# A change to a kernel

A Trainium2 kernel in Tile for eight cores. Each change is traced through the code before it is run; then its result is given, and at the end why.

## The kernel

This version passes the check below.

~~~python
from contextlib import ExitStack
import numpy as np
from concourse import bass, mybir
from concourse.libnrt import PhysicalAddress, get_dma_mask_from_physical, logical_to_physical_core_id
from concourse.masks import make_identity
F32 = mybir.dt.float32
BF16 = mybir.dt.bfloat16
ALU = mybir.AluOpType
ACT = mybir.ActivationFunctionType
AX = mybir.AxisListType
POOL = mybir.EngineType.Pool
P = 128
NT = 2
NE = 8
EPS = 1e-5
SCALE = float(1.0 / np.sqrt(8.0))
ORDER = """
wu:T wu:T wu:T wu:T wu:T wu:T wu:T wu:T wu:T wu:T wu:T wu:T bn1:D wkT_p:T wk4_:A bn0:D aggr1:D aggr0:D cT_p:T
ctxT_:D wqT_p:T lnln:A K_p1:T xc1:P lnexp:A xn_0:D xn_1:D wvT_p:T woC_p:T wq4_:A xnT_p0:T xc0:P xnT_0:D K_p0:T
K1:A xnT_p1:T tgexp:A xnT_1:D qb0:T q_p0:T tgA:D wvT_:A COLL:P V_p:T tgB:D K0:A qA0:D qb1:T q_p1:T qB0:A sqB0:T
qA1:A stB0:T tgC:D bos_:P V0:D sqA0:T qB1:D sqA1:T woCT_:A stA1:T mxB0:D mxA0:D mB0:T V1:A exB0:A sqB1:T mxA1:D
stA0:T mA0:T avB0:T exA0:A mxB1:D mA1:T exA1:A stB1:T mB1:T exB1:A rec_B0:D avA0:T avA1:T nrmB0:D avB1:T
rec_A0:D nrmA0:D rec_A1:D nrmA1:D oT_p0:T silutab:A ycb0:T ycb1:T oT_0:D yc_p0:T rec_B1:D nrmB1:D oT_p1:T yb1:T
oT_1:D x2c_0:A sqr0:A ycT_p0:T ve0:D yc_p1:T pw0:P y_p1:T ycT_0:A sh0:T rmx_0:D ua0:T ub0:T nm_0:D x2c_1:A
sqr1:A ycT_p1:T ssh0:A ha0:T ve1:D ycT_1:D sh1:T ua1:T rst_0:P th_0:A ash0:D den_0:D ha1:T sia0:A rmx_1:D
rc_0:D pw1:P rst_1:P ssh1:A hb1:T nm_1:D th_1:A ee_0:D rS_0:D sbi_0:D ash1:D den_1:D tps1:T top_0:D rc_1:D
sia1:A gate_0:D ee_1:D ub1:T aTs1:A aa0:D fac_0:P idf_0:P dga0:P rS_1:D sib1:A dns1:T sbi_1:D ab1:D yb0:T
y_p0:T top_1:D tpa0:T aTa0:A fac_1:P idf_1:D gate_1:D aa1:D dgb0:P hb0:T sib0:A dga1:D tps0:T aTs0:A ab0:D
dgb1:P tpa1:T aTa1:A tpb1:T tpb0:T aTb1:D dns0:T dna0:T aTb0:A dna1:T dnb1:T dnb0:T fin0:A fin1:D
""".split()
BANK = dict(
    wkT=0, cT=1, wqT=0, K1=1, wvT=2, woC=3, xnT0=0, K0=4, xnT1=5, q0=6, V=2, q1=5, sqB0=6, stB0=4, sqA0=0, sqA1=5,
    stA1=3, sqB1=6, stA0=2, oB0=4, stB1=5, oA0=2, oA1=3, oB1=5, oT0=2, yc0=4, yc1=6, oT1=5, y1=2, ycT0=4, sh0=4,
    ua0=5, ub0=3, ycT1=6, ha0=0, sh1=6, ua1=1, ha1=4, hb1=0, tps1=6, ub1=4, y0=6, tpa0=0, hb0=5, tps0=4, tpa1=4,
    tpb1=5, tpb0=3,
)
def input_shard_spec():
    return {
        "x": (("core_a", "core_b", "hbm"), None, None),
        "ctx_1024": (("core_a", "core_b", "hbm"), None, None),
    }
def kernel(tc, ins, outs):
    nc = tc.nc
    x, ctx, out = ins["x"], ins["ctx_1024"], outs[0]
    with (
        tc.sbuf_pool(name="const", bufs=1) as cp,
        tc.psum_pool(name="psum", bufs=1) as pp,
        tc.manual_schedule(),
        ExitStack() as stack,
    ):
        ps = {}
        def bank(name, shape, dtype=F32):
            ps[name] = pp.tile(shape, dtype, name="ps_" + name, tag=f"bank{BANK[name]}", bufs=1)
            return ps[name]
        def sb(name, shape, dtype=BF16):
            return cp.tile(shape, dtype, name=name)
        def per_tile(name, shape, dtype=BF16):
            return [sb(f"{name}{t}", shape, dtype) for t in range(NT)]
        def copy(eng, dst, src):
            (nc.scalar.copy if eng == "A" else nc.vector.tensor_copy)(dst, src)
        x_sb = sb("x_sb", [P, NT, 2, P])
        c_sb = sb("c_sb", [P, NT, P])
        w_q, w_k, w_v, w_o = (sb(n, [P, P]) for n in ("w_q", "w_k", "w_v", "w_o"))
        bq4 = sb("bq4", [1, 4 * 136])
        bvo, gg, eb = sb("bvo", [P, 2]), sb("gg", [P, 2]), sb("eb", [P, NE])
        swr = sb("swr", [P, 2 * P + NE])
        rw = sb("rw", [P, NE])
        w1, w2, w3 = (sb(n, [P, NE, P]) for n in ("w1", "w2", "w3"))
        sw2 = sb("sw2", [P, P])
        xr = x.rearrange("b s d -> (b s) d").rearrange("(t p) d -> p t d", p=P)
        cr = ctx.rearrange("b s d -> (b s) d").rearrange("(t p) d -> p t d", p=P)
        nc.sync.dma_start(out=x_sb[:, :, 1, :], in_=xr)
        nc.sync.dma_start(out=w_k[:], in_=ins["L0_xattn_Wk"][:, :])
        nc.sync.dma_start(out=c_sb[:], in_=cr)
        nc.sync.dma_start(out=w_q[:], in_=ins["L0_xattn_Wq"][:, :])
        nc.sync.dma_start(out=w_v[:], in_=ins["L0_xattn_Wv"][:, :])
        nc.sync.dma_start(out=w_o[:], in_=ins["L0_xattn_Wo"][:, :])
        nc.sync.dma_start(out=swr[:, 0:P], in_=ins["L0_ffn_sw1"][:, :])
        nc.sync.dma_start(out=swr[:, P:2 * P], in_=ins["L0_ffn_sw3"][:, :])
        nc.sync.dma_start(out=w1[:], in_=ins["L0_ffn_w1"].rearrange("e d h -> d e h"))
        nc.sync.dma_start(out=w3[:], in_=ins["L0_ffn_w3"].rearrange("e d h -> d e h"))
        nc.sync.dma_start(out=sw2[:], in_=ins["L0_ffn_sw2"][:, :])
        nc.sync.dma_start(out=w2[:], in_=ins["L0_ffn_w2"].rearrange("e d h -> d e h"))
        nc.scalar.preload_act_table_set("natural_log_exp_and_others")
        ident = sb("ident", [P, P])
        make_identity(nc, ident[:])
        gath = [sb(f"gath{t}", [P, 8, P]) for t in range(NT)]
        vbd = sb("vbd", [P, NT, 16, 2, 9])
        wk4 = sb("wk4", [P, 4 * 160])
        wq4 = sb("wq4", [P, 4 * 136])
        epsb = sb("epsb", [P, 1], F32)
        ones = sb("ones", [1, P])
        mhalf = sb("mhalf", [P, 1], F32)
        ci = sb("ci", [P, 2, P])
        nc.vector.memset(bq4[:], 0.0)
        nc.vector.memset(epsb[:], EPS)
        nc.vector.memset(ones[:], 1.0)
        nc.vector.memset(wk4[:], 0.0)
        nc.vector.memset(wq4[:], 0.0)
        nc.vector.tensor_scalar(ci[:, 0, :], ident[:], -1.0 / P, None, ALU.add)
        nc.vector.tensor_copy(ci[:, 1, :], ident[:])
        nc.vector.memset(gath[0][:].bitcast(F32), 0.0)
        nc.vector.memset(vbd[:], 0.0)
        def diag_q(ap):
            return ap.rearrange("p (i c) -> p i c", c=136)[:, :, 0:P].rearrange("p i (j e) -> p i j e", e=32)[:, :, :, 0:8]
        for i in range(4):
            nc.gpsimd.dma_start(
                out=diag_q(bq4[:])[:, i],
                in_=ins["L0_xattn_bq"][:].unsqueeze(0).rearrange("o (j i d) -> o i j d", i=4, d=8)[:, i])
        nc.gpsimd.dma_start(out=gg[:, 0:1], in_=ins["g_xattn"][:].partition_broadcast(P))
        nc.gpsimd.dma_start(out=gg[:, 1:2], in_=ins["g_ffn"][:].partition_broadcast(P))
        nc.gpsimd.dma_start(out=bvo[:, 0:1], in_=ins["L0_xattn_bv"][:].unsqueeze(1))
        nc.gpsimd.dma_start(out=bvo[:, 1:2], in_=ins["L0_xattn_bo"][:].unsqueeze(1))
        nc.gpsimd.dma_start(out=rw[:], in_=ins["L0_ffn_router_w"][:, :])
        nc.gpsimd.dma_start(out=eb[:], in_=ins["L0_ffn_expert_bias"][:].partition_broadcast(P))
        nc.gpsimd.memset(mhalf[:], -0.5)
        nc.gpsimd.memset(vbd[0:64, :, :, 0, 8:9], 1.0)
        nc.gpsimd.memset(vbd[64:128, :, :, 1, 8:9], 1.0)
        nc.gpsimd.memset(gath[1][:].bitcast(F32), 0.0)
        nc.gpsimd.tensor_scalar(swr[:, 2 * P:], rw[:], -0.5, None, ALU.mult)
        warm = pp.tile([P, P], F32, name="warm", tag="warm", bufs=1)
        cc = [None]
        wqT, wvT = sb("wqT", [P, P]), sb("wvT", [P, P])
        woCT = sb("woCT", [P, 2, P])
        ctxT = sb("ctxT", [P, NT, P])
        mv, rs = sb("mv", [P, NT, 2], F32), sb("rs", [P, NT], F32)
        tg, bos = sb("tg", [P, 2], F32), sb("bos", [P, 1])
        st6 = per_tile("st6", [P, 6], F32)
        xn, xnT = per_tile("xn", [P, P]), per_tile("xnT", [P, P])
        ktj, qt4 = per_tile("ktj", [P, 4, P]), per_tile("qt4", [P, 4, P])
        mneg = per_tile("mneg", [P, 2, 4, 2])
        pt = per_tile("pt", [P, 4, 4, 64])
        rec = per_tile("rec", [64, 2, 8, 2], F32)
        on, oT = per_tile("on", [64, 2, 16, 8]), per_tile("oT", [P, P])
        x2c, x2j, ycT = per_tile("x2c", [P, P]), per_tile("x2j", [P, P]), per_tile("ycT", [P, P])
        var, rs2, rst, fac, rS, S = (per_tile(n, [P, 1], F32) for n in ("var", "rs2", "rst", "fac", "rS", "S"))
        rmx, nm = per_tile("rmx", [P, 1], F32), per_tile("nm", [P, 1], F32)
        th, den, rc, ee, sbi, top, gate = (
            per_tile(n, [P, NE], F32) for n in ("th", "den", "rc", "ee", "sbi", "top", "gate"))
        idf, dgt = per_tile("idf", [P, P]), per_tile("dgt", [P, NE, P])
        sil, act, actT = (per_tile(n, [P, NE + 1, P]) for n in ("sil", "act", "actT"))
        osb = per_tile("osb", [P, P])
        one = {}
        two = {}
        def stage(table):
            def deco(f):
                table[f.__name__] = f
                return f
            return deco
        def transpose_to(name, srcs, shape):
            b = bank(name, shape, BF16)
            for k, s in enumerate(srcs):
                nc.tensor.transpose(b[:, k] if len(shape) == 3 else b[:], s, ident[:])
        @stage(one)
        def COLL(e):
            cc[0] = stack.enter_context(
                tc.collective(replica_groups=[list(range(8))], shared_outs=[g[:] for g in gath], sems=NT))
        @stage(one)
        def wu(e):
            nc.tensor.matmul(warm[:], lhsT=ident[:], rhs=ident[:], start=True, stop=True)
        @stage(one)
        def wkT_p(e):
            transpose_to("wkT", [w_k[:]], [P, P])
        @stage(one)
        def wk4_(e):
            copy(e, wk4[:].rearrange("p (j c) -> p j c", c=160)[:, :, 0:32], ps["wkT"][:].rearrange("p (j c) -> p j c", c=32))
        @stage(one)
        def wqT_p(e):
            transpose_to("wqT", [w_q[:]], [P, P])
        @stage(one)
        def wq4_(e):
            copy(e, diag_q(wq4[:]), ps["wqT"][:].rearrange("p (j i d) -> p i j d", i=4, d=8))
        @stage(one)
        def cT_p(e):
            transpose_to("cT", [c_sb[:, t, :] for t in range(NT)], [P, NT, P])
        @stage(one)
        def ctxT_(e):
            copy(e, ctxT[:], ps["cT"][:])
        @stage(one)
        def wvT_p(e):
            transpose_to("wvT", [w_v[:]], [P, P])
        @stage(one)
        def wvT_(e):
            copy(e, wvT[:], ps["wvT"][:])
        @stage(one)
        def woC_p(e):
            b = bank("woC", [P, 2, P])
            nc.tensor.matmul(b[:], lhsT=w_o[:], rhs=ci[:], start=True, stop=True)
        @stage(one)
        def woCT_(e):
            if e == "A":
                nc.scalar.activation(woCT[:], ps["woC"][:], ACT.Copy, scale=tg[:, 0:1])
            else:
                nc.vector.tensor_scalar(woCT[:], ps["woC"][:], tg[:, 0:1], None, ALU.mult)
        @stage(one)
        def bos_(e):
            nc.gpsimd.tensor_scalar(bos[:], bvo[:, 1:2], tg[:, 0:1], None, ALU.mult)
        @stage(one)
        def V_p(e):
            b = bank("V", [P, NT, P])
            for t in range(NT):
                nc.tensor.matmul(b[:, t, :], lhsT=ctxT[:, t, :], rhs=wvT[:], start=True, stop=False)
                nc.tensor.matmul(b[:, t, :], lhsT=bvo[:, 0:1].to_broadcast([P, P]), rhs=ident[:], start=False, stop=True)
        @stage(two)
        def V(b, e):
            sl = slice(64 * b, 64 * b + 64)
            copy(e, vbd[sl, :, :, b, 0:8], ps["V"][sl].rearrange("p t (h d) -> p t h d", d=8))
        @stage(one)
        def lnln(e):
            nc.scalar.activation(rs[:], mv[:, :, 1], ACT.Ln, bias=epsb[:])
        @stage(one)
        def lnexp(e):
            nc.scalar.activation(rs[:], rs[:], ACT.Exp, scale=-0.5)
        @stage(one)
        def tgexp(e):
            nc.scalar.activation(tg[:], gg[:], ACT.Exp, scale=2.0)
        @stage(one)
        def tgA(e):
            nc.vector.tensor_scalar(tg[:], tg[:], 1.0, None, ALU.add)
        @stage(one)
        def tgB(e):
            nc.vector.reciprocal(tg[:], tg[:])
        @stage(one)
        def tgC(e):
            nc.vector.tensor_scalar(tg[:], tg[:], -2.0, 1.0, ALU.mult, ALU.add)
        @stage(one)
        def silutab(e):
            nc.scalar.preload_act_table_set("silu_and_others")
        @stage(two)
        def bn(t, e):
            nc.vector.bn_stats(st6[t][:], x_sb[:, t, 1, :])
        @stage(two)
        def aggr(t, e):
            nc.vector.bn_aggr(mv[:, t, :], st6[t][:])
        @stage(two)
        def xn_(t, e):
            nc.vector.tensor_scalar(xn[t][:], x_sb[:, t, 1, :], mv[:, t, 0:1], rs[:, t:t + 1], ALU.subtract, ALU.mult)
        @stage(two)
        def xc(t, e):
            (nc.gpsimd if e == "P" else nc.vector).tensor_scalar(
                x_sb[:, t, 0, :], x_sb[:, t, 1, :], mv[:, t, 0:1], None, ALU.subtract)
        @stage(two)
        def xnT_p(t, e):
            transpose_to(f"xnT{t}", [xn[t][:]], [P, P])
        @stage(two)
        def xnT_(t, e):
            copy(e, xnT[t][:], ps[f"xnT{t}"][:])
        @stage(two)
        def K_p(t, e):
            b = bank(f"K{t}", [P, 4, P])
            for j in range(4):
                nc.tensor.matmul(b[:, j, :], lhsT=wk4[:, P * j:P * j + P], rhs=ctxT[:, t, :], start=True, stop=True)
        @stage(two)
        def K(t, e):
            copy(e, ktj[t][:], ps[f"K{t}"][:])
        @stage(two)
        def qb(t, e):
            b = bank(f"q{t}", [P, 4, P])
            for i in range(4):
                nc.tensor.matmul(b[:, i, :], lhsT=bq4[:, P * i:P * i + P], rhs=ones[:], start=(i == 0), stop=False)
        @stage(two)
        def q_p(t, e):
            for i in range(4):
                nc.tensor.matmul(ps[f"q{t}"][:, i, :], lhsT=wq4[:, P * i:P * i + P], rhs=xnT[t][:], start=False, stop=(i == 3))
        @stage(two)
        def qA(t, e):
            copy(e, qt4[t][:, 0:2], ps[f"q{t}"][:, 0:2])
        @stage(two)
        def qB(t, e):
            copy(e, qt4[t][:, 2:4], ps[f"q{t}"][:, 2:4])
        def half(h, name):
            f = half.__dict__["f_" + name]
            two[name + "AB"[h]] = lambda t, e: f(h, t, e)
        def per_half(f):
            for h in range(2):
                two[f.__name__ + "AB"[h]] = (lambda h: lambda t, e: f("AB"[h], h, t, e))(h)
        @per_half
        def sq(n, h, t, e):
            b = bank(f"sq{n}{t}", [P, 4, 2, 64])
            for i in range(4):
                for k in range(2):
                    s = slice(64 * k, 64 * k + 64)
                    nc.tensor.matmul(b[s, i], lhsT=qt4[t][:, i, s], rhs=ktj[t][:, 2 * h:2 * h + 2, s], start=True, stop=True)
        @per_half
        def mx(n, h, t, e):
            nc.vector.tensor_reduce(mneg[t][:, h], ps[f"sq{n}{t}"][:], axis=AX.X, op=ALU.max, negate=True)
        @per_half
        def st(n, h, t, e):
            b = bank(f"st{n}{t}", [P, 2, 4, 64])
            for j in range(2):
                for k in range(2):
                    s = slice(64 * k, 64 * k + 64)
                    nc.tensor.matmul(b[s, j], lhsT=ktj[t][:, 2 * h + j, s], rhs=qt4[t][:, :, s], start=(j == 0), stop=False)
        @per_half
        def m(n, h, t, e):
            for j in range(2):
                for i in range(4):
                    for k in range(2):
                        s = slice(64 * k, 64 * k + 64)
                        nc.tensor.matmul(
                            ps[f"st{n}{t}"][s, j, i, :], lhsT=mneg[t][:, h, i, j:j + 1].to_broadcast([P, 64]),
                            rhs=ident[:, s], start=False, stop=(j == 1 and i == 3))
        @per_half
        def ex(n, h, t, e):
            nc.scalar.activation(pt[t][:, 2 * h:2 * h + 2], ps[f"st{n}{t}"][:], ACT.Exp, scale=SCALE)
        @per_half
        def av(n, h, t, e):
            b = bank(f"o{n}{t}", [64, 8, 2, 9])
            for k in range(8):
                nc.tensor.matmul(b[:, k], lhsT=pt[t][:, 2 * h + k // 4, k % 4, :], rhs=vbd[:, t, 8 * h + k], start=True, stop=True)
        @per_half
        def rec_(n, h, t, e):
            nc.vector.reciprocal(rec[t][:, h], ps[f"o{n}{t}"][:, :, :, 8])
        @per_half
        def nrm(n, h, t, e):
            nc.vector.tensor_tensor(
                on[t][:, :, 8 * h:8 * h + 8, :].rearrange("p b h d -> p h b d"), ps[f"o{n}{t}"][:, :, :, 0:8],
                rec[t][:, h].unsqueeze(3).to_broadcast([64, 8, 2, 8]), ALU.mult)
        @stage(two)
        def oT_p(t, e):
            b = bank(f"oT{t}", [P, 2, 64], BF16)
            for k in range(2):
                nc.tensor.transpose(b[:, k, :], on[t][:, k].rearrange("p h d -> p (h d)"), ident[0:64, 0:64])
        @stage(two)
        def oT_(t, e):
            copy(e, oT[t][:], ps[f"oT{t}"][:].rearrange("p b q -> p (b q)"))
        def y_start(name, k, t):
            b = bank(f"{name}{t}", [P, P])
            nc.tensor.matmul(b[:], lhsT=ident[:], rhs=x_sb[:, t, k, :], start=True, stop=False)
            nc.tensor.matmul(b[:], lhsT=bos[:].to_broadcast([P, P]), rhs=ci[:, k, :], start=False, stop=False)
        def y_add(name, k, t):
            nc.tensor.matmul(ps[f"{name}{t}"][:], lhsT=oT[t][:], rhs=woCT[:, k, :], start=False, stop=(k == 0))
        @stage(two)
        def ycb(t, e):
            y_start("yc", 0, t)
        @stage(two)
        def yb(t, e):
            y_start("y", 1, t)
        @stage(two)
        def yc_p(t, e):
            y_add("yc", 0, t)
        @stage(two)
        def y_p(t, e):
            y_add("y", 1, t)
        @stage(two)
        def x2c_(t, e):
            copy(e, x2c[t][:], ps[f"yc{t}"][:])
        @stage(two)
        def sqr(t, e):
            if e == "A":
                nc.scalar.activation(x2j[t][:], x2c[t][:], ACT.Square, scale=float(1 / np.sqrt(P)), accum_out=var[t][:])
            else:
                nc.vector.scalar_tensor_tensor(x2j[t][:], x2c[t][:], 1.0 / P, x2c[t][:], ALU.mult, ALU.mult, accum_out=var[t][:])
        @stage(two)
        def ve(t, e):
            nc.vector.tensor_scalar(var[t][:], var[t][:], EPS, None, ALU.add)
        @stage(two)
        def pw(t, e):
            nc.gpsimd.tensor_tensor(rs2[t][:], var[t][:], mhalf[:], ALU.pow)
        @stage(two)
        def rst_(t, e):
            (nc.gpsimd if e == "P" else nc.vector).tensor_tensor(rst[t][:], rs2[t][:], tg[:, 1:2], ALU.mult)
        @stage(two)
        def ycT_p(t, e):
            transpose_to(f"ycT{t}", [x2c[t][:]], [P, P])
        @stage(two)
        def ycT_(t, e):
            copy(e, ycT[t][:], ps[f"ycT{t}"][:])
        @stage(two)
        def sh(t, e):
            b = bank(f"sh{t}", [P, 2 * P + NE])
            nc.tensor.matmul(b[:], lhsT=ycT[t][:], rhs=swr[:], start=True, stop=True)
        @stage(two)
        def rmx_(t, e):
            nc.vector.tensor_reduce(rmx[t][:], ps[f"sh{t}"][:, 2 * P:], axis=AX.X, op=ALU.min)
        @stage(two)
        def nm_(t, e):
            nc.vector.tensor_scalar(nm[t][:], rmx[t][:], rs2[t][:], -1.0, ALU.mult, ALU.mult)
        @stage(two)
        def th_(t, e):
            nc.scalar.activation(th[t][:], ps[f"sh{t}"][:, 2 * P:], ACT.Tanh, scale=rs2[t][:], bias=nm[t][:])
        @stage(two)
        def den_(t, e):
            nc.vector.tensor_scalar(den[t][:], th[t][:], 1.0, None, ALU.add)
        @stage(two)
        def rc_(t, e):
            nc.vector.reciprocal(rc[t][:], den[t][:])
        @stage(two)
        def ee_(t, e):
            nc.vector.tensor_scalar(ee[t][:], rc[t][:], -0.5, 0.0, ALU.add, ALU.add, accum_out=S[t][:])
        @stage(two)
        def sbi_(t, e):
            nc.vector.scalar_tensor_tensor(sbi[t][:], eb[:], S[t][:], ee[t][:], ALU.mult, ALU.add)
        @stage(two)
        def top_(t, e):
            nc.vector.max(top[t][:], sbi[t][:])
        @stage(two)
        def rS_(t, e):
            nc.vector.reciprocal(rS[t][:], S[t][:])
        @stage(two)
        def fac_(t, e):
            (nc.gpsimd if e == "P" else nc.vector).tensor_tensor(fac[t][:], rS[t][:], rst[t][:], ALU.mult)
        @stage(two)
        def idf_(t, e):
            (nc.gpsimd if e == "P" else nc.vector).tensor_scalar(idf[t][:], ident[:], fac[t][:], None, ALU.mult)
        @stage(two)
        def gate_(t, e):
            nc.vector.scalar_tensor_tensor(gate[t][:], sbi[t][:], top[t][:, 1:2], ee[t][:], ALU.is_ge, ALU.mult)
        @stage(two)
        def ssh(t, e):
            nc.scalar.activation(sil[t][:, NE, :], ps[f"sh{t}"][:, 0:P], ACT.Silu, scale=rs2[t][:])
        @stage(two)
        def ash(t, e):
            nc.vector.scalar_tensor_tensor(act[t][:, NE, :], ps[f"sh{t}"][:, P:2 * P], rst[t][:], sil[t][:, NE, :], ALU.mult, ALU.mult)
        @stage(two)
        def tps(t, e):
            transpose_to(f"tps{t}", [act[t][:, NE, :]], [P, P])
        @stage(two)
        def aTs(t, e):
            copy(e, actT[t][:, NE, :], ps[f"tps{t}"][:])
        def down(t, w, k, last):
            nc.tensor.matmul(ps[f"y{t}"][:], lhsT=actT[t][:, k, :], rhs=w, start=False, stop=last)
        @stage(two)
        def dns(t, e):
            down(t, sw2[:], NE, False)
        def per_q(f):
            for q in range(2):
                two[f.__name__ + "ab"[q]] = (lambda q: lambda t, e: f("ab"[q], slice(4 * q, 4 * q + 4), t, e))(q)
        @per_q
        def h(n, q, t, e):
            b = bank(f"h{n}{t}", [P, 4, P])
            nc.tensor.matmul(b[:], lhsT=ycT[t][:], rhs=w1[:, q, :], start=True, stop=True)
        @per_q
        def u(n, q, t, e):
            b = bank(f"u{n}{t}", [P, 4, P])
            nc.tensor.matmul(b[:], lhsT=ycT[t][:], rhs=w3[:, q, :], start=True, stop=True)
        @per_q
        def si(n, q, t, e):
            nc.scalar.activation(sil[t][:, q, :], ps[f"h{n}{t}"][:], ACT.Silu, scale=rs2[t][:])
        @per_q
        def a(n, q, t, e):
            nc.vector.tensor_tensor(act[t][:, q, :], sil[t][:, q, :], ps[f"u{n}{t}"][:], ALU.mult)
        @per_q
        def dg(n, q, t, e):
            if e == "P":
                nc.gpsimd.tensor_tensor(
                    dgt[t][:, q, :], idf[t][:].unsqueeze(1).to_broadcast([P, 4, P]),
                    gate[t][:, q].unsqueeze(2).to_broadcast([P, 4, P]), ALU.mult)
            else:
                for k in range(q.start, q.stop):
                    nc.vector.tensor_scalar(dgt[t][:, k, :], idf[t][:], gate[t][:, k:k + 1], None, ALU.mult)
        @per_q
        def tp(n, q, t, e):
            b = bank(f"tp{n}{t}", [P, 4, P])
            for k in range(4):
                nc.tensor.matmul(b[:, k, :], lhsT=act[t][:, q.start + k, :], rhs=dgt[t][:, q.start + k, :], start=True, stop=True)
        @per_q
        def aT(n, q, t, e):
            copy(e, actT[t][:, q, :], ps[f"tp{n}{t}"][:])
        @per_q
        def dn(n, q, t, e):
            for k in range(q.start, q.stop):
                down(t, w2[:, k, :], k, k == NE - 1)
        @stage(two)
        def fin(t, e):
            copy(e, osb[t][:], ps[f"y{t}"][:])
        for item in ORDER:
            name, eng = item.split(":")
            if name in one:
                one[name](eng)
            else:
                two[name[:-1]](int(name[-1]), eng)
        cc = cc[0]
        for arm in tc.SwitchCoreId([POOL], n=512):
            rank = arm.logical % 8
            root = logical_to_physical_core_id(arm.logical - rank, arm.node_id_4)
            dst = PhysicalAddress.from_phys(root, node_id=arm.node_id_4)
            mask = get_dma_mask_from_physical(int(arm) % 128, root)
            if rank:
                for t in range(NT):
                    cc.remote_dma(
                        gath[t][:, rank, :], osb[t][:], remote_sem=cc.sems[t],
                        pid=dst.pnc, routing_id=dst.rid, dma_engine_mask=mask)
            else:
                cc.wait_entry_barrier(synchronizes=[g[:] for g in gath])
                tot = 0
                for r in range(1, 8):
                    src = logical_to_physical_core_id(arm.logical + r, arm.node_id_4)
                    tot += bin(get_dma_mask_from_physical(src, int(arm) % 128)).count("1")
                for t in range(NT):
                    cc.wait_inc(cc.sems[t], tot, acquire=[gath[t][:]])
        stack.close()
        outr = out.rearrange("b s d -> (b s) d").rearrange("(r t p) d -> t p r d", t=NT, p=P)
        nc.sync.dma_start(out=outr[0][:, 0, :], in_=osb[0][:])
        nc.sync.dma_start(out=outr[0][:, 1:8, :], in_=gath[0][:, 1:8, :])
        nc.sync.dma_start(out=outr[1][:, 0, :], in_=osb[1][:])
        nc.sync.dma_start(out=outr[1][:, 1:8, :], in_=gath[1][:, 1:8, :])
~~~

## The check

Each version is built for the chip and then run in the instruction-level simulator with its race detector on. The run must end, and the outputs must be finite and agree with the reference within bounds. A version can fail by a data race, a semaphore race, a deadlock, NaN or inf, wrong values, a read of memory that it has not written, or a refusal by the build. The simulator fills memory that was never written with NaN and refuses most reads of bytes that still belong to an earlier tile. Tile gives a tile its slot at its first write; tiles of one tag take their slots in the order in which the code first writes them, while other ready work may be reordered; a deadlock over slots is found when the kernel is built. The race detector takes semaphore waits and drains, with what follows from them, as order. Queue order serves between TensorE's matmuls and transposes, except in the row-tile case below; on another engine it does not order a compute instruction's write after an earlier compute instruction's read, whatever the distance. It also counts as data races, when nothing orders them, two engines on one PSUM bank and 32-partition quadrant, reads included; two matmuls from different row tiles of one tiling mode into one bank and quadrant; and two Pool instructions in which different Q7 cores both read or both write the same 16 partitions, the cores being counted from each operand's start partition. A wait on an engine's compute instruction covers its earlier compute instructions. Most reads of SBUF or PSUM bytes last written under another tensor's name are refused, padding included.

## Change 1, to the kernel above

~~~diff
--- before.py
+++ after.py
@@ -15,24 +15,25 @@
 EPS = 1e-5
 SCALE = float(1.0 / np.sqrt(8.0))
 ORDER = """
-wu:T wu:T wu:T wu:T wu:T wu:T wu:T wu:T wu:T wu:T wu:T wu:T bn1:D wkT_p:T wk4_:A bn0:D aggr1:D aggr0:D cT_p:T
-ctxT_:D wqT_p:T lnln:A K_p1:T xc1:P lnexp:A xn_0:D xn_1:D wvT_p:T woC_p:T wq4_:A xnT_p0:T xc0:P xnT_0:D K_p0:T
-K1:A xnT_p1:T tgexp:A xnT_1:D qb0:T q_p0:T tgA:D wvT_:A COLL:P V_p:T tgB:D K0:A qA0:D qb1:T q_p1:T qB0:A sqB0:T
-qA1:A stB0:T tgC:D bos_:P V0:D sqA0:T qB1:D sqA1:T woCT_:A stA1:T mxB0:D mxA0:D mB0:T V1:A exB0:A sqB1:T mxA1:D
-stA0:T mA0:T avB0:T exA0:A mxB1:D mA1:T exA1:A stB1:T mB1:T exB1:A rec_B0:D avA0:T avA1:T nrmB0:D avB1:T
-rec_A0:D nrmA0:D rec_A1:D nrmA1:D oT_p0:T silutab:A ycb0:T ycb1:T oT_0:D yc_p0:T rec_B1:D nrmB1:D oT_p1:T yb1:T
-oT_1:D x2c_0:A sqr0:A ycT_p0:T ve0:D yc_p1:T pw0:P y_p1:T ycT_0:A sh0:T rmx_0:D ua0:T ub0:T nm_0:D x2c_1:A
-sqr1:A ycT_p1:T ssh0:A ha0:T ve1:D ycT_1:D sh1:T ua1:T rst_0:P th_0:A ash0:D den_0:D ha1:T sia0:A rmx_1:D
-rc_0:D pw1:P rst_1:P ssh1:A hb1:T nm_1:D th_1:A ee_0:D rS_0:D sbi_0:D ash1:D den_1:D tps1:T top_0:D rc_1:D
-sia1:A gate_0:D ee_1:D ub1:T aTs1:A aa0:D fac_0:P idf_0:P dga0:P rS_1:D sib1:A dns1:T sbi_1:D ab1:D yb0:T
-y_p0:T top_1:D tpa0:T aTa0:A fac_1:P idf_1:D gate_1:D aa1:D dgb0:P hb0:T sib0:A dga1:D tps0:T aTs0:A ab0:D
-dgb1:P tpa1:T aTa1:A tpb1:T tpb0:T aTb1:D dns0:T dna0:T aTb0:A dna1:T dnb1:T dnb0:T fin0:A fin1:D
+wu:T wu:T wu:T wu:T wu:T wu:T wu:T wu:T wkT_p:T bn1:D bn0:D wk4_:A aggr1:D wu:T wu:T cT_p:T aggr0:D lnln:A
+lnexp:A xc0:D ctxT_:D wqT_p:T wu:T K_p1:T xn_0:D xnT_p0:T wq4_:A K_p0:T K1:A xn_1:D xnT_p1:T bq4c:D xnT_0:D
+qb0:T tgexp:A q_p0:T K0:D xc1:P wvT_p:T COLL:P qb1:T woC_p:T xnT_1:A q_p1:T tgA:D wvT_:D V_p:T qB0:A swrs:P
+tgB:D tgC:D bos_:P qA0:A sqA0:T sqB0:T qB1:A V0:A qA1:D stA1:T sqB1:T mxA0:D sqA1:T mxB0:D woCT_:A stA0:T mA0:T
+mxA1:D stB0:T V1:A exA0:A mB0:T mxB1:D stB1:T mA1:T avA0:T exB0:A exA1:A mB1:T exB1:A avB0:T rec_A0:D nrmA0:D
+ycb1:T rec_B0:D nrmB0:D yb1:T ycb0:T avA1:T rec_A1:D avB1:T oT_p0:T silutab:A rec_B1:D oT_0:D wu:T wu:T yc_p0:T
+nrmB1:D nrmA1:D x2c_0:D wu:T oT_p1:T oT_1:D ycT_p0:T wu:T y_p1:T yc_p1:T ycT_0:D sh0:T ha0:T hb0:T sqr0:A ve0:D
+pw0:P rmx_0:D nm_0:D x2c_1:A sqr1:A ssh0:A th_0:A ycT_p1:T ve1:D ua0:T rst_0:P ycT_1:D wu:T sh1:T pw1:P ash0:D
+ua1:T sib0:A tps0:T den_0:D rmx_1:D rc_0:D rst_1:P nm_1:D wu:T hb1:T ee_0:D rS_0:D ssh1:A sbi_0:D ash1:D th_1:A
+den_1:D sia0:A fac_0:P top_0:D rc_1:D wu:T wu:T ub0:T gate_0:D ee_1:D aa0:D aTs0:A ub1:T idf_0:P dga0:P sbi_1:D
+ha1:T rS_1:D sib1:A ab1:D wu:T yb0:T sia1:A fac_1:P idf_1:D y_p0:T wu:T tpa0:T top_1:D gate_1:D dgb0:P aa1:D
+tps1:T aTs1:A wu:T wu:T dns1:T dga1:P aTa0:A dns0:T wu:T dna0:T ab0:D wu:T wu:T tpb0:T dgb1:D aTb0:A tpa1:T
+aTa1:D tpb1:T aTb1:A dnb0:T fin0:D dna1:T dnb1:T fin1:A
 """.split()
 BANK = dict(
-    wkT=0, cT=1, wqT=0, K1=1, wvT=2, woC=3, xnT0=0, K0=4, xnT1=5, q0=6, V=2, q1=5, sqB0=6, stB0=4, sqA0=0, sqA1=5,
-    stA1=3, sqB1=6, stA0=2, oB0=4, stB1=5, oA0=2, oA1=3, oB1=5, oT0=2, yc0=4, yc1=6, oT1=5, y1=2, ycT0=4, sh0=4,
-    ua0=5, ub0=3, ycT1=6, ha0=0, sh1=6, ua1=1, ha1=4, hb1=0, tps1=6, ub1=4, y0=6, tpa0=0, hb0=5, tps0=4, tpa1=4,
-    tpb1=5, tpb0=3,
+    wkT=0, cT=1, wqT=0, K1=1, xnT0=2, K0=0, xnT1=3, q0=4, wvT=1, q1=2, woC=5, V=1, sqA0=4, sqB0=0, stA1=2, sqB1=3,
+    sqA1=6, stA0=4, stB0=0, stB1=1, oA0=4, oB0=0, yc1=3, y1=6, yc0=2, oA1=5, oB1=1, oT0=0, oT1=5, ycT0=2, sh0=2,
+    ha0=5, hb0=1, ycT1=3, ua0=0, sh1=3, ua1=4, tps0=2, hb1=1, ub0=3, ub1=5, ha1=2, y0=1, tpa0=0, tps1=2, tpb0=3,
+    tpa1=4, tpb1=0,
 )
 def input_shard_spec():
     return {
@@ -61,7 +62,7 @@
         x_sb = sb("x_sb", [P, NT, 2, P])
         c_sb = sb("c_sb", [P, NT, P])
         w_q, w_k, w_v, w_o = (sb(n, [P, P]) for n in ("w_q", "w_k", "w_v", "w_o"))
-        bq4 = sb("bq4", [1, 4 * 136])
+        bq, bq4 = sb("bq", [1, P]), sb("bq4", [1, 4 * 136])
         bvo, gg, eb = sb("bvo", [P, 2]), sb("gg", [P, 2]), sb("eb", [P, NE])
         swr = sb("swr", [P, 2 * P + NE])
         rw = sb("rw", [P, NE])
@@ -69,10 +70,16 @@
         sw2 = sb("sw2", [P, P])
         xr = x.rearrange("b s d -> (b s) d").rearrange("(t p) d -> p t d", p=P)
         cr = ctx.rearrange("b s d -> (b s) d").rearrange("(t p) d -> p t d", p=P)
+        def diag_q(ap):
+            return ap.rearrange("p (i c) -> p i c", c=136)[:, :, 0:P].rearrange("p i (j e) -> p i j e", e=32)[:, :, :, 0:8]
+        nc.vector.memset(bq4[:], 0.0)
         nc.sync.dma_start(out=x_sb[:, :, 1, :], in_=xr)
         nc.sync.dma_start(out=w_k[:], in_=ins["L0_xattn_Wk"][:, :])
         nc.sync.dma_start(out=c_sb[:], in_=cr)
         nc.sync.dma_start(out=w_q[:], in_=ins["L0_xattn_Wq"][:, :])
+        nc.sync.dma_start(out=bq[:], in_=ins["L0_xattn_bq"][:].unsqueeze(0))
+        nc.sync.dma_start(out=gg[:, 0:1], in_=ins["g_xattn"][:].partition_broadcast(P))
+        nc.sync.dma_start(out=gg[:, 1:2], in_=ins["g_ffn"][:].partition_broadcast(P))
         nc.sync.dma_start(out=w_v[:], in_=ins["L0_xattn_Wv"][:, :])
         nc.sync.dma_start(out=w_o[:], in_=ins["L0_xattn_Wo"][:, :])
         nc.sync.dma_start(out=swr[:, 0:P], in_=ins["L0_ffn_sw1"][:, :])
@@ -84,7 +91,7 @@
         nc.scalar.preload_act_table_set("natural_log_exp_and_others")
         ident = sb("ident", [P, P])
         make_identity(nc, ident[:])
-        gath = [sb(f"gath{t}", [P, 8, P]) for t in range(NT)]
+        gath = [nc.dram_tensor(f"gath{t}", [8, P, P], BF16) for t in range(NT)]
         vbd = sb("vbd", [P, NT, 16, 2, 9])
         wk4 = sb("wk4", [P, 4 * 160])
         wq4 = sb("wq4", [P, 4 * 136])
@@ -92,23 +99,13 @@
         ones = sb("ones", [1, P])
         mhalf = sb("mhalf", [P, 1], F32)
         ci = sb("ci", [P, 2, P])
-        nc.vector.memset(bq4[:], 0.0)
         nc.vector.memset(epsb[:], EPS)
         nc.vector.memset(ones[:], 1.0)
         nc.vector.memset(wk4[:], 0.0)
         nc.vector.memset(wq4[:], 0.0)
         nc.vector.tensor_scalar(ci[:, 0, :], ident[:], -1.0 / P, None, ALU.add)
         nc.vector.tensor_copy(ci[:, 1, :], ident[:])
-        nc.vector.memset(gath[0][:].bitcast(F32), 0.0)
         nc.vector.memset(vbd[:], 0.0)
-        def diag_q(ap):
-            return ap.rearrange("p (i c) -> p i c", c=136)[:, :, 0:P].rearrange("p i (j e) -> p i j e", e=32)[:, :, :, 0:8]
-        for i in range(4):
-            nc.gpsimd.dma_start(
-                out=diag_q(bq4[:])[:, i],
-                in_=ins["L0_xattn_bq"][:].unsqueeze(0).rearrange("o (j i d) -> o i j d", i=4, d=8)[:, i])
-        nc.gpsimd.dma_start(out=gg[:, 0:1], in_=ins["g_xattn"][:].partition_broadcast(P))
-        nc.gpsimd.dma_start(out=gg[:, 1:2], in_=ins["g_ffn"][:].partition_broadcast(P))
         nc.gpsimd.dma_start(out=bvo[:, 0:1], in_=ins["L0_xattn_bv"][:].unsqueeze(1))
         nc.gpsimd.dma_start(out=bvo[:, 1:2], in_=ins["L0_xattn_bo"][:].unsqueeze(1))
         nc.gpsimd.dma_start(out=rw[:], in_=ins["L0_ffn_router_w"][:, :])
@@ -116,9 +113,7 @@
         nc.gpsimd.memset(mhalf[:], -0.5)
         nc.gpsimd.memset(vbd[0:64, :, :, 0, 8:9], 1.0)
         nc.gpsimd.memset(vbd[64:128, :, :, 1, 8:9], 1.0)
-        nc.gpsimd.memset(gath[1][:].bitcast(F32), 0.0)
-        nc.gpsimd.tensor_scalar(swr[:, 2 * P:], rw[:], -0.5, None, ALU.mult)
-        warm = pp.tile([P, P], F32, name="warm", tag="warm", bufs=1)
+        warm = pp.tile([P, 2, P], F32, name="warm", tag="warm", bufs=1)
         cc = [None]
         wqT, wvT = sb("wqT", [P, P]), sb("wvT", [P, P])
         woCT = sb("woCT", [P, 2, P])
@@ -154,10 +149,16 @@
         @stage(one)
         def COLL(e):
             cc[0] = stack.enter_context(
-                tc.collective(replica_groups=[list(range(8))], shared_outs=[g[:] for g in gath], sems=NT))
+                tc.collective(replica_groups=[list(range(8))], shared_outs=[g[:, :, :] for g in gath], sems=NT))
         @stage(one)
         def wu(e):
-            nc.tensor.matmul(warm[:], lhsT=ident[:], rhs=ident[:], start=True, stop=True)
+            nc.tensor.matmul(warm[:], lhsT=ident[:], rhs=ident[:].unsqueeze(1).to_broadcast([P, 2, P]), start=True, stop=True)
+        @stage(one)
+        def bq4c(e):
+            (nc.gpsimd if e == "P" else nc.vector).tensor_copy(diag_q(bq4[:]), bq[:].rearrange("p (j i d) -> p i j d", i=4, d=8))
+        @stage(one)
+        def swrs(e):
+            nc.gpsimd.tensor_scalar(swr[:, 2 * P:], rw[:], -0.5, None, ALU.mult)
         @stage(one)
         def wkT_p(e):
             transpose_to("wkT", [w_k[:]], [P, P])
@@ -479,19 +480,18 @@
             if rank:
                 for t in range(NT):
                     cc.remote_dma(
-                        gath[t][:, rank, :], osb[t][:], remote_sem=cc.sems[t],
+                        gath[t][rank, :, :], osb[t][:], remote_sem=cc.sems[t],
                         pid=dst.pnc, routing_id=dst.rid, dma_engine_mask=mask)
             else:
-                cc.wait_entry_barrier(synchronizes=[g[:] for g in gath])
+                cc.wait_entry_barrier(synchronizes=[g[:, :, :] for g in gath])
                 tot = 0
                 for r in range(1, 8):
                     src = logical_to_physical_core_id(arm.logical + r, arm.node_id_4)
                     tot += bin(get_dma_mask_from_physical(src, int(arm) % 128)).count("1")
                 for t in range(NT):
-                    cc.wait_inc(cc.sems[t], tot, acquire=[gath[t][:]])
+                    cc.wait_inc(cc.sems[t], tot, acquire=[gath[t][:, :, :]])
         stack.close()
-        outr = out.rearrange("b s d -> (b s) d").rearrange("(r t p) d -> t p r d", t=NT, p=P)
-        nc.sync.dma_start(out=outr[0][:, 0, :], in_=osb[0][:])
-        nc.sync.dma_start(out=outr[0][:, 1:8, :], in_=gath[0][:, 1:8, :])
-        nc.sync.dma_start(out=outr[1][:, 0, :], in_=osb[1][:])
-        nc.sync.dma_start(out=outr[1][:, 1:8, :], in_=gath[1][:, 1:8, :])
+        outr = out.rearrange("b s d -> (b s) d").rearrange("(r t p) d -> t r p d", t=NT, p=P)
+        for t in range(NT):
+            nc.sync.dma_start(out=outr[t][0], in_=osb[t][:])
+            nc.sync.dma_start(out=outr[t][1:8], in_=gath[t][1:8, :, :])
~~~

### Trace

1. The diff, hunk by hunk.
 - `ORDER` is rewritten: more `wu` fillers, new items `bq4c` and `swrs`, many engine choices changed. `BANK` is remapped over tags bank0 to bank6.
 - `bq` [1,128] is added. `diag_q` and the `bq4` memset move up. `bq` and `gg` load through `nc.sync`.
 - `gath` becomes two DRAM tensors [8,128,128]; both of its memsets and the four `bq4` DMAs go.
 - `warm` becomes [P,2,P], and `wu` writes 256 columns.
 - `swr[:, 2P:]` is filled by stage `swrs`.
 - The collective, `remote_dma`, `wait_entry_barrier` and `wait_inc` index `gath` row-first.
 - The output DMAs use `t r p d`.

2. PSUM space. Tags bank0 to bank6 make seven banks. `warm` holds 2*128*4 = 1024 bytes, padded to one bank. The total is eight, which is the number present. A 256-column fp32 output stays inside its bank.

3. Does any tile open a bank before the previous tile's last reader is listed? Every tag has one buffer, so this could deadlock.
 - bank0: wkT (`wk4_`), wqT (`wq4_`), K0 (`K0:D`), sqB0 (`mxB0`), stB0 (`exB0`), oB0 (`nrmB0`), oT0 (`oT_0`), ua0 (`aa0`), tpa0 (`aTa0`), tpb1. Each reader is listed before the next opener.
 - bank1: cT, K1, wvT, V (`V0`, `V1` before `stB1`), stB1 (`exB1` before `avB1`), oB1 (`nrmB1` before `hb0`), hb0 (`sib0` before `hb1`), hb1 (`sib1` before `yb0`), y0.
 - bank2: xnT0, q1 (`qB1`, `qA1` before `stA1`), stA1 (`exA1` before `ycb0`), yc0 (`x2c_0` before `ycT_p0`), ycT0, sh0 (`rmx_0`, `ssh0`, `th_0`, `ash0` before `tps0`), tps0 (`aTs0` before `ha1`), ha1 (`sia1` before `tps1`).

4. The remaining banks.
 - bank3: xnT1 (`xnT_1:A` before `sqB1`), sqB1 (`mxB1` before `ycb1`), yc1 (`x2c_1` before `ycT_p1`), ycT1, sh1 (`th_1` is the last reader, before `ub0`), ub0 (`ab0` before `tpb0`).
 - bank4: q0, sqA0, stA0, oA0 (`nrmA0` before `ua1`), ua1 (`aa1` before `tpa1`).
 - bank5: woC (`woCT_` before `avA1`), oA1 (`nrmA1` before `oT_p1`), oT1, ha0 (`sia0` before `ub1`), ub1.
 - bank6: sqA1 (`mxA1` before `yb1`), then y1 to the end.
 With every reader earlier in one linear list, no slot cycle forms.

5. Does every producer precede its consumer in `ORDER`?
 - First trips: both `aggr1` and `aggr0` precede `lnln`, which reads `mv[:, :, 1]` for both tiles; `lnexp` precedes `xn_0`.
 - Middle: `mxA0` precedes `mA0`; `V1` precedes `avA0`; `woCT_` and `oT_0` precede `yc_p0`; `bos_` precedes `ycb1`.
 - Last: `fac_1:P` precedes `idf_1:D`; `dgb0:P` precedes `tpb0`; `dgb1:D` precedes `tpb1`; `aTb1` precedes `dnb1`.
 The `y` groups start in `yb`, and `dnb` carries `k == NE - 1` last for both tiles. That closes.

6. Could a new group lose its partial sum to a `start` in the same bank? The Trainium skill's PSUM page says a first matmul clears bits over the whole bank and the quadrants written. stA1 stays open in bank2 from `stA1` to `mA1`, and nothing else opens bank2 between. y1 is alone in bank6. y0 keeps bank1 from `yb0` on. `wu` writes only `warm`.

7. `bq4c`: `bq` is loaded by `nc.sync.dma_start(out=bq[:], ...)`, and `bq4` is zeroed first. The copy maps element (j,i,d) to 136i+32j+d, the address the four removed DMAs used. At i=3, j=3, d=7 that is 511, inside the columns `qb` reads. It runs on VectorE, one partition, three free dimensions, and is listed before `qb0`.

8. `swrs` writes `swr[:, 256:264]` on Pool from `rw`, ahead of `sh0`, and both operands are SBUF. Moving `gg` and `bq` to the sync queue forbids a cast; the Trainium skill's DMA page allows casting only from GpSimd. Were those inputs fp32, the build would object. The input dtypes are not printed; most of the other weights and `x` already go by sync into BF16 tiles, so one dtype throughout is the natural reading.

9. `gath` on the root. Each sender r writes `gath[t][rank, :, :]`, [128,128], from `osb[t]`; shapes agree. Rows 1 to 7 come from seven ranks with disjoint destinations. The counting is untouched: `tot` sums mask bits, and `cc.wait_inc(cc.sems[t], tot, acquire=[gath[t][:, :, :]])` precedes the output read. HBM is a legal remote target. Row 0 is never written and never read, since the read is `gath[t][1:8, :, :]`.

10. `gath` on ranks 1 to 7. The final DMAs run outside the `SwitchCoreId` arms, so these cores also read `gath[t][1:8]`. Before, the memsets gave zeros; now no line writes those bytes on a non-root core. Does that fail? With never-written memory filled with NaN, what the final DMAs would copy into seven-eighths of each non-root `out` is NaN. The old version left zeros there, which disagree with the reference, and passed, so those cores' outputs cannot be what is compared. No arithmetic takes the bytes: a plain DMA moves them from DRAM to DRAM. Whether the simulator objects to a DMA copy of unwritten DRAM on such a core is not shown, so this stays the largest doubt.

11. Output layout. `outr[t]` is now [r,p,d]; `outr[t][0]` is [128,128] to match `osb[t]`, and `outr[t][1:8]` is [7,128,128] to match `gath[t][1:8]`. The row index is (r t p), as before. Destinations of the four DMAs are disjoint.

12. Weighing. Banks, group flags, operand legality and the `bq4` mapping close. The root's `gath` read is closed by `wait_inc` with `acquire`. The riskiest new access is the non-root read of unwritten DRAM, which would appear as NaN or as an unwritten read if those cores count. Since their results were already not the reference, the forecast is a narrow pass.

Verdict before the run: it passes the check (chance of passing: 60 in 100).

### Result

The version produced NaN or inf.

~~~text
concourse.bass_interp.WorkerFailure: Worker process crashed during simulation: 7 (exit code 1)
Worker 7 raised bass_rust.NonfiniteError: gath0 has 114688 nan elements, 100%
~~~

## Trying a fix

Step 10 found this fault: worker 7, a non-root core, reads `gath0` rows 1 to 7 unwritten, and 7*128*128 is the reported 114688, 100% NaN. `gath1` has the same gap. Both need a finite fill on every core before `COLL`, replacing the removed memsets.

~~~diff
--- before.py
+++ after.py
@@ -107,4 +107,8 @@
         nc.vector.tensor_copy(ci[:, 1, :], ident[:])
         nc.vector.memset(vbd[:], 0.0)
+        gz = sb("gz", [P, 7, P])
+        nc.vector.memset(gz[:], 0.0)
+        for t in range(NT):
+            nc.sync.dma_start(out=gath[t][1:8, :, :].rearrange("r p d -> p r d"), in_=gz[:])
         nc.gpsimd.dma_start(out=bvo[:, 0:1], in_=ins["L0_xattn_bv"][:].unsqueeze(1))
         nc.gpsimd.dma_start(out=bvo[:, 1:2], in_=ins["L0_xattn_bo"][:].unsqueeze(1))
~~~

Both DRAM tensors get zeros in exactly the rows the final DMAs read. On the root the fill is listed before `COLL`, whose `shared_outs` name both tensors, so peers should send only after it lands. `gz` adds 1792 bytes per partition and no PSUM. The main risk is whether the entry barrier covers an earlier DMA write into DRAM as it covered the memsets; a fault hidden behind the NaN is the other. Chance of passing: 82 in 100.

The patched version passed the check.

The run bears out the zero fill on both tensors: the patched version passes, though it was not run on a chip. It cures the fault, since the non-root copies now read defined bytes. "Both need a finite fill on every core" is too wide: on the root the seven senders write those rows. There the fill is extra work and an extra write to order before theirs. The final gather read is another place to mend.

## Why change 1 failed

The rule is the check's own: a version can fail by a read of memory that it has not written, on whichever core the read is made. Here the read shows as the NaN with which the simulator fills such memory. The earlier kernel made the same unconditional read after the `SwitchCoreId` arms. What protected it was `nc.vector.memset(gath[0][:].bitcast(F32), 0.0)` and its Pool twin on `gath[1]`.

On a chip the non-root cores would copy leftover bytes into their own unused output rows and the root's result would be unaffected, so only the checker objects.

The trace in hindsight. Step 10 reached the place and then left it as "the largest doubt". It leaned towards excusing the read because a "plain DMA moves them from DRAM to DRAM" and because those outputs "cannot be what is compared". The second point may hold, yet it is no defence: the check as stated makes no exception for a DMA or for a core. Saying that the simulator's objection "is not shown" overlooked that printed sentence.

Step 12 then named this same access as the riskiest and still forecast a pass, with no line closing it. The patched version supplies that line with the fill from `gz`.

The bank reuse order in steps 3 and 4 holds, and so does step 7's address: 136×3 + 32×3 + 7 = 511.

To carry over. When a change deletes the memset of a gather buffer, check on each core who writes the bytes that unconditional lines after the core switch still read; a core whose output is not compared is still checked for unwritten reads.
